# A change to a kernel

A Trainium2 kernel in Tile for eight cores. Each change is traced through the code before it is run; then its result is given, and at the end why.

## The inputs

From the reference program:

~~~python
kernel_name = 'mk_seq_postln_d2_jaxref_r8_d93e1b'
~~~

The reference program's inputs, by name, type and shape, before any split over the cores:

~~~text
L0_attn_hidden_states: bfloat16 [4, 256, 256]
L0_attn_Wq_a: bfloat16 [256, 192]
L0_attn_q_norm_w: bfloat16 [192]
L0_attn_Wq_b: bfloat16 [192, 3072]
L0_attn_Wk_rope: bfloat16 [256, 64]
L0_attn_Wkv_a: bfloat16 [256, 64]
L0_attn_kv_norm_w: bfloat16 [64]
L0_attn_Wkv_b: bfloat16 [64, 4096]
L0_attn_Wo: bfloat16 [2048, 256]
L0_ffn_gate_w: bfloat16 [16, 256]
L0_ffn_gate_up_proj: bfloat16 [16, 256, 256]
L0_ffn_down_proj: bfloat16 [16, 128, 256]
L1_attn_Wq: bfloat16 [256, 2048]
L1_attn_Wk: bfloat16 [256, 512]
L1_attn_Wv: bfloat16 [256, 512]
L1_attn_Wo: bfloat16 [2048, 256]
L1_attn_bo: bfloat16 [256]
L1_ffn_weight: bfloat16 [256, 256]
L1_ffn_bias: bfloat16 [256]
~~~

## The kernel

This version passes the check below.

~~~python
import math
import numpy as np
import ml_dtypes
import concourse.bass as bass
import concourse.tile as tile
from concourse import mybir
BF = mybir.dt.bfloat16
F16 = mybir.dt.float16
F32 = mybir.dt.float32
AF = mybir.ActivationFunctionType
ALU = mybir.AluOpType
AX = mybir.AxisListType
P = 128
ALL8 = ("core_a", "core_b", "hbm")
def input_shard_spec():
    return {
        "L0_attn_hidden_states": (("core_a", "core_b"), None, None),
        "L0_attn_Wq_b": (None, ALL8),
        "L0_attn_Wkv_b": (None, ALL8),
        "L0_attn_Wo": (ALL8, None),
    }
def _positions(par):
    return 2 * np.arange(128) + par
KPOS = (128 * np.arange(2)[:, None, None] + np.arange(2)[None, :, None] + 2 * np.arange(64)[None, None, :]).reshape(-1)
def _rope_tables():
    t = np.arange(256, dtype=np.float32)
    inv0 = (1.0 / 10000.0 ** (np.arange(0, 64, 2, dtype=np.float32) / 64)).astype(np.float32)
    f0 = inv0[:, None] * t[None, :]
    c0 = np.tile(np.cos(f0), (4, 1))
    s0 = np.tile(np.concatenate([-np.sin(f0), np.sin(f0)], 0), (2, 1))
    inv1 = (1.0 / 10000.0 ** (np.arange(0, 128, 2, dtype=np.float32) / 128)).astype(np.float32)
    f1 = np.repeat(inv1[:, None] * t[None, :], 2, axis=0)
    sign = np.where(np.arange(128) % 2 == 0, -1.0, 1.0)[:, None]
    return c0, s0, np.cos(f1), np.sin(f1) * sign
def _tables():
    c0, s0, c1, s1 = _rope_tables()
    si = np.zeros((128, 2, 16, 64))
    for l in range(2):
        for q in range(64):
            si[l * 64 + q, l, :, q] = 2.0 ** (-np.arange(1, 17) * 0.5)
    si = si.reshape(128, 2048).astype(np.float16)
    static1 = np.concatenate([c1[:, KPOS], s1[:, KPOS]], axis=1).astype(np.float16)
    dyn, late, dynb = [], [], []
    for par in range(2):
        pos = _positions(par)
        lo, hi = pos[:64], pos[64:]
        keys = np.arange(256)
        mlo = np.where(keys[None, :128] <= np.tile(lo, 2)[:, None], 0.0, -30000.0)
        mhi = np.where(keys[None, 128:] <= np.tile(hi, 2)[:, None], 0.0, -30000.0)
        k01 = np.concatenate([KPOS[:128, None] <= lo[None, :], KPOS[128:, None] <= hi[None, :]], axis=1).astype(np.float64)
        dyn.append(np.concatenate([c0[:, pos], s0[:, pos], mlo, mhi], axis=1))
        late.append(np.concatenate([c1[:, pos], s1[:, pos], k01, np.ones((128, 64))], axis=1))
        dynb.append(np.where(KPOS[None, :] <= pos[:, None], KPOS[None, :] - pos[:, None] + 0.0, -1e30))
    t0k = np.concatenate([c0, s0], axis=1).astype(np.float16)
    return t0k, static1, si, np.stack(dyn).astype(np.float16), np.stack(late).astype(np.float16), np.stack(dynb).astype(np.float32).astype(ml_dtypes.bfloat16)
def kernel(tc, ins, outs):
    nc = tc.nc
    t0k_np, s1_np, si_np, dyn_np, late_np, dynb_np = _tables()
    t0k_d = nc.inline_tensor(t0k_np, name="k_t0k")
    late_d = nc.inline_tensor(late_np, name="k_late")
    s1_d = nc.inline_tensor(s1_np, name="k_s1")
    si_d = nc.inline_tensor(si_np, name="k_si")
    dyn_d = nc.inline_tensor(dyn_np, name="k_dyn")
    dynb_d = nc.inline_tensor(dynb_np, name="k_dynb")
    W = dyn_np.shape[2]
    x_d = ins["L0_attn_hidden_states"]
    out_d = outs[0]
    from contextlib import ExitStack
    ET = mybir.EngineType
    with ExitStack() as es:
        cp = es.enter_context(tc.tile_pool(name="const", bufs=1))
        wk = es.enter_context(tc.tile_pool(name="work", bufs=2))
        ps = es.enter_context(tc.tile_pool(name="psum", bufs=2, space=bass.MemoryType.PSUM))
        pool_order = es.enter_context(ExitStack())
        pool_order.enter_context(tc.manual_schedule())
        nbufs = {"A": 2, "S": 2, "T": 2, "O": 1, "C": 1}
        def pt(tag, name, shape=None, dt=F32):
            return ps.tile(shape or [P, 512], dt, name=name, tag=tag, bufs=nbufs[tag])
        mm = nc.tensor.matmul
        T = nc.tensor.transpose
        kw = dict(skip_group_check=True)
        TT = nc.vector.tensor_tensor
        MUL, ADD = ALU.mult, ALU.add
        identb = cp.tile([P, P], BF, name="identb")
        nc.gpsimd.memset(identb[:], 0.0)
        nc.gpsimd.affine_select(
            out=identb[:], in_=identb[:], compare_op=ALU.not_equal, fill=1.0, base=0, pattern=[[-1, P]], channel_multiplier=1
        )
        mhalf = cp.tile([P, 2], F32, name="mhalf")
        nc.gpsimd.memset(mhalf[:], -0.5)
        inve = cp.tile([P, 2], F32, name="inve")
        nc.gpsimd.memset(inve[:], math.exp(-1.0))
        wall = cp.tile([96, 8, 512], F16, name="wall")
        vall = cp.tile([P, 8, 256], F16, name="vall")
        first = ExitStack()
        cc = first.enter_context(tc.collective(replica_groups=[list(range(8))], shared_outs=[wall[:], vall[:]], sems=2))
        recv, recv2 = cc.sems
        ones_row = cp.tile([1, P], BF, name="ones_row")
        nc.vector.memset(ones_row[:], 1.0)
        one1 = cp.tile([1, 1], F32, name="one1")
        nc.scalar.activation(out=one1[:], in_=ones_row[0:1, 0:1], func=AF.Exp)
        eps1 = cp.tile([P, 1], F32, name="eps1")
        junk = cp.tile([P, 512], BF, name="junk")
        nc.vector.memset(junk[:], 0.0)
        kvc = cp.tile([P, 2, 65], F16, name="kvc")
        nc.vector.memset(kvc[:, :, 64:65], 1.0)
        V1 = cp.tile([P, 2, 4, 129], F16, name="V1")
        nc.vector.memset(V1[:, :, :, 128:129], 1.0)
        comb = cp.tile([P, P], BF, name="comb")
        nc.vector.memset(comb[:], 0.0)
        c_ps = pt("C", "c_ps", [P, 512])
        mm(c_ps[:], lhsT=junk[:, 0:128], rhs=junk[:], start=True, stop=False, **kw)
        def warm(bank, n, rhs=None):
            r = junk[:, 0:256] if rhs is None else rhs
            for _ in range(n):
                mm(bank[:, 256:512], lhsT=junk[:, 0:128], rhs=r, start=(bank is not c_ps), stop=(bank is not c_ps), **kw)
        def rsqrt(dst, src, eps):
            nc.vector.tensor_scalar(out=src, in0=src, scalar1=eps, scalar2=None, op0=ADD)
            nc.gpsimd.tensor_tensor(out=dst, in0=src, in1=mhalf[:, 0 : dst.shape[1]], op=ALU.pow)
        eng = {"D": nc.vector, "G": nc.gpsimd}
        cpy = {"D": nc.vector.tensor_copy, "A": nc.scalar.copy, "G": nc.gpsimd.tensor_copy}
        wqb_s = cp.tile([96, 2, 384], BF, name="wqb_s")
        nc.sync.dma_start(out=wqb_s[:], in_=ins["L0_attn_Wq_b"][:, :].rearrange("(c p) n -> p c n", p=96))
        wkvb_s = cp.tile([64, 512], BF, name="wkvb_s")
        nc.scalar.dma_start(out=wkvb_s[:], in_=ins["L0_attn_Wkv_b"][:, :])
        x_all = cp.tile([P, 2, 256], BF, name="x_all")
        nc.sync.dma_start(out=x_all[:], in_=x_d[0].rearrange("(t p) d -> p t d", p=P))
        wqa = cp.tile([P, 2, 192], BF, name="wqa")
        nc.scalar.dma_start(out=wqa[:], in_=ins["L0_attn_Wq_a"][:, :].rearrange("(c p) n -> p c n", p=P))
        wkva = cp.tile([P, 2, 64], BF, name="wkva")
        nc.sync.dma_start(out=wkva[:], in_=ins["L0_attn_Wkv_a"][:, :].rearrange("(c p) n -> p c n", p=P))
        wo_s = cp.tile([P, 2, 256], BF, name="wo_s")
        nc.scalar.dma_start(out=wo_s[:], in_=ins["L0_attn_Wo"][:, :].rearrange("(h p) n -> p h n", p=P))
        wkr = cp.tile([P, 2, 64], BF, name="wkr")
        nc.sync.dma_start(out=wkr[:], in_=ins["L0_attn_Wk_rope"][:, :].rearrange("(c p) n -> p c n", p=P))
        qnw = cp.tile([96, 2], BF, name="qnw")
        kvw = cp.tile([P, 1], BF, name="kvw")
        tab0k_t = cp.tile([P, 512], F16, name="tab0k")
        with nc.allow_non_contiguous_dma(reason="norm weight"):
            nc.gpsimd.dma_start(out=qnw[:], in_=ins["L0_attn_q_norm_w"][:].rearrange("(c p) -> p c", p=96))
            for j in range(2):
                nc.gpsimd.dma_start(out=kvw[j * 64 : j * 64 + 64, :], in_=ins["L0_attn_kv_norm_w"][:].unsqueeze(1))
        nc.sync.dma_start(out=tab0k_t[:], in_=t0k_d[:, :])
        pid_a = nc.scalar.partition_id()
        bi_a = pid_a // 2
        dyn = cp.tile([P, W], F16, name="dyn")
        nc.scalar.dma_start(out=dyn[:], in_=dyn_d[bass.ds(pid_a % 2, 1), :, :].rearrange("a p w -> (a p) w"))
        pid_v = nc.vector.partition_id()
        par_v, bi_v = pid_v % 2, pid_v // 2
        pid = nc.partition_id(engines=[ET.SP])
        par = pid % 2
        late = cp.tile([P, 448], F16, name="late")
        tabx = dyn[:, 0:256]
        mlo, mhi = dyn[:, 256:384], dyn[:, 384:512]
        tab1 = late[:, 0:256]
        k01 = late[:, 256:448]
        tab0k = tab0k_t[:]
        iota16 = cp.tile([P, 16], F32, name="iota16")
        for e in range(16):
            nc.gpsimd.memset(iota16[:, e : e + 1], float(e))
        ident16 = cp.tile([P, P], F16, name="ident16")
        nc.vector.tensor_copy(out=ident16[:], in_=identb[:])
        ident = ident16[:]
        ident32 = cp.tile([P, P], F32, name="ident32")
        nc.vector.tensor_copy(out=ident32[:], in_=identb[:])
        scale0 = 1.0 / math.sqrt(192.0)
        warm(c_ps, 4)
        wT_ps = pt("T", "wT_ps", [P, 640], BF)
        for c in range(2):
            for j in range(2):
                T(wT_ps[:, j * 192 + c * 96 : j * 192 + c * 96 + 96], wqb_s[:, c, j * 192 : j * 192 + 128], identb[0:96, 0:96])
        for j in range(2):
            T(wT_ps[:, 384 + j * 64 : 448 + j * 64], wkvb_s[:, j * 256 : j * 256 + 128], identb[0:64, 0:64])
        for j in range(2):
            T(wT_ps[:, 512 + j * 64 : 576 + j * 64], wkvb_s[:, j * 256 + 128 : j * 256 + 256], identb[0:64, 0:64])
        wT = cp.tile([P, 640], BF, name="wT")
        nc.vector.tensor_copy(out=wT[:, 0:512], in_=wT_ps[:, 0:512])
        nc.scalar.copy(out=wT[:, 512:640], in_=wT_ps[:, 512:640])
        pay = cp.tile([96, 2, 4, 64], F16, name="pay")
        nc.vector.tensor_copy(out=pay[:, :, 2, :], in_=wqb_s[:, :, 128:192])
        nc.vector.tensor_copy(out=pay[:, :, 3, :], in_=wqb_s[:, :, 320:384])
        xT_ps = pt("S", "xT_ps", [P, 2, 2, 128], BF)
        for t in range(2):
            for c in range(2):
                T(xT_ps[:, c, t, :], x_all[:, t, c * 128 : c * 128 + 128], identb[:])
        xT = cp.tile([P, 2, 256], BF, name="xT")
        nc.scalar.copy(out=xT[:], in_=xT_ps[:].rearrange("p c t q -> p c (t q)"))
        abs_ps = pt("A", "abs_ps", [P, 2, 2, 64])
        for j in range(2):
            for c in range(2):
                mm(abs_ps[0:96, c, 1 - j, :], lhsT=wT[:, j * 192 + c * 96 : j * 192 + c * 96 + 96], rhs=wT[:, 384 + j * 64 : 448 + j * 64], start=True, stop=True)
        nc.vector.tensor_copy(out=pay[:, :, 0:2, :], in_=abs_ps[0:96])
        inc = cc.remote_dma_broadcast_einops(wall[:], pay[:].rearrange("p c a w -> p (c a w)"), remote_sem=recv, repeat="R p f -> S p R f")
        xoT = cp.tile([P, 2, 128], BF, name="xoT")
        nc.vector.tensor_copy(
            out=xoT[:].rearrange("p c (l q) -> p (c l) q", l=2),
            in_=xT[:].rearrange("p c (l q r) -> p (c l) q r", l=2, r=2)[:, :, :, bass.ds(par_v, 1)].rearrange("p m q a -> p m (q a)"),
        )
        wkr4 = cp.tile([P, 2, 2, 2, 2, 32], BF, name="wkr4")
        wkrh = wkr[:].rearrange("p c (g w) -> p c g w", g=2)
        for d in range(2):
            nc.vector.tensor_copy(out=wkr4[:, :, 0, d], in_=wkrh)
            nc.vector.tensor_copy(out=wkr4[:, :, 1, d, 0], in_=wkrh[:, :, 1])
            nc.vector.tensor_copy(out=wkr4[:, :, 1, d, 1], in_=wkrh[:, :, 0])
        kva_ps = pt("A", "kva_ps", [P, 2, 64])
        for t in range(2):
            for c in range(2):
                mm(kva_ps[:, t, :], lhsT=xT[:, c, t * 128 : t * 128 + 128], rhs=wkva[:, c, :], start=(c == 0), stop=(c == 1))
        qa_ps = pt("O", "qa_ps", [P, 192])
        for c in range(2):
            mm(qa_ps[:], lhsT=xoT[:, c, :], rhs=wqa[:, c, :], start=(c == 0), stop=(c == 1))
        kr_ps = pt("S", "kr_ps", [P, 2, 256])
        for v in range(2):
            for c in range(2):
                mm(kr_ps[:, v, :], lhsT=wkr4[:, c, v].rearrange("p d h w -> p (d h w)"), rhs=xT[:, c, :], start=(c == 0), stop=(c == 1))
        ssq = wk.tile([P, 1], F32, name="ssq")
        ssk = wk.tile([P, 2], F32, name="ssk")
        sq = wk.tile([P, 192], F32, name="sq")
        rq = wk.tile([P, 1], F32, name="rq")
        rk = wk.tile([P, 2], F32, name="rk")
        sqk = wk.tile([P, 2, 64], F32, name="sqk")
        for t in range(2):
            nc.scalar.activation(out=sqk[:, t], in_=kva_ps[:, t, :], func=AF.Square, scale=0.125, accum_out=ssk[:, t : t + 1])
        nc.scalar.activation(out=sq[:, 0:192], in_=qa_ps[:], func=AF.Square, scale=1.0 / math.sqrt(192.0), accum_out=ssq[:])
        rsqrt(rq[:], ssq[:], 1e-6)
        rsqrt(rk[:], ssk[:], 1e-6)
        qnw32 = cp.tile([96, 2], F32, name="qnw32")
        nc.vector.tensor_scalar(out=qnw32[:], in0=qnw[:], scalar1=scale0, scalar2=None, op0=MUL)
        kvw32 = cp.tile([P, 1], F32, name="kvw32")
        nc.vector.tensor_copy(out=kvw32[:], in_=kvw[:])
        vo_ps = pt("A", "vo_ps", [P, 256])
        for j in range(2):
            mm(vo_ps[j * 64 : j * 64 + 64, :], lhsT=wT[:, 512 + j * 64 : 576 + j * 64], rhs=wo_s[:, j, :], start=True, stop=True)
        qn = wk.tile([P, 192], F16, name="qn")
        nc.vector.tensor_scalar(out=qn[:], in0=qa_ps[:], scalar1=rq[:, 0:1], scalar2=None, op0=MUL)
        kt = wk.tile([P, 2, 256], F16, name="kt")
        TT(out=kt[:].rearrange("p v k -> p (v k)"), in0=kr_ps[:].rearrange("p v k -> p (v k)"), in1=tab0k, op=MUL)
        warm(c_ps, 2)
        qT_ps = pt("T", "qT_ps", [P, 2, 128], F16)
        for c in range(2):
            T(qT_ps[0:96, c, :], qn[:, c * 96 : c * 96 + 96], ident)
        qT = cp.tile([96, 2, 2, 64], F16, name="qT")
        qTf = qT[:].rearrange("p c l q -> p c (l q)")
        for c in range(2):
            nc.scalar.activation(out=qTf[:, c], in_=qT_ps[0:96, c], func=AF.Copy, scale=qnw32[:, c : c + 1])
        at_ps = c_ps[:, 0:256]
        for c in range(2):
            mm(at_ps[:, c * 128 : c * 128 + 128], lhsT=xoT[:, c, :], rhs=identb[:], start=False, stop=False, **kw)
        kvd = wk.tile([P, 2, 2, 64], F16, name="kvd")
        TT(
            out=kvd[:],
            in0=kva_ps[:].unsqueeze(2).to_broadcast([P, 2, 2, 64]),
            in1=rk[:].unsqueeze(2).unsqueeze(3).to_broadcast([P, 2, 2, 64]),
            op=MUL,
        )
        warm(c_ps, 2)
        kvT_ps = pt("T", "kvT_ps", [P, 2, 128], F16)
        for t in range(2):
            T(kvT_ps[:, t, :], kvd[:, t].rearrange("p d c -> p (d c)"), ident)
        warm(c_ps, 2)
        KE = cp.tile([P, 256], F16, name="KE")
        KO = cp.tile([P, 256], F16, name="KO")
        TT(out=KE[0:64, :], in0=kt[0:64, 0, :], in1=kt[0:64, 1, :], op=ADD)
        TT(out=KO[64:128, :], in0=kt[64:128, 0, :], in1=kt[64:128, 1, :], op=ADD)
        payv = cp.tile([P, 256], F16, name="payv")
        nc.scalar.activation(out=payv[:], in_=vo_ps[:], func=AF.Copy, scale=kvw32[:, 0:1])
        inc2 = cc.remote_dma_broadcast_einops(vall[:], payv[:], remote_sem=recv2, repeat="R p f -> S p R f")
        gup = cp.tile([P, 16, 2, 256], BF, name="gup")
        dwn = cp.tile([P, 16, 256], BF, name="dwn")
        wq1 = cp.tile([P, 2, 2048], BF, name="wq1")
        fw = cp.tile([P, 2, 256], BF, name="fw")
        nc.gpsimd.tensor_copy(out=fw[0:1, 0, 0:1], in_=payv[0:1, 0:1])
        kvTv = kvT_ps[:].rearrange("p t k -> p (t k)")
        def scaled(dst, src, sc, e):
            if e == "A":
                nc.scalar.activation(out=dst, in_=src, func=AF.Copy, scale=sc)
            else:
                nc.vector.tensor_scalar(out=dst, in0=src, scalar1=sc, scalar2=None, op0=MUL)
        def kel(e):
            scaled(KE[64:128, :], kvTv[64:128], kvw32[64:128, 0:1], e)
        def kol(e):
            scaled(KO[0:64, :], kvTv[0:64], kvw32[0:64, 0:1], e)
        def kvcc(e):
            cpy[e](out=kvc[:, :, 0:64], in_=kvd[:, :, 0, :])
        cc.wait_inc(recv, inc, acquire=[wall[:]])
        cc.wait_inc(recv2, inc2, acquire=[vall[:]])
        first.close()
        def ld(out, in_):
            nc.sync.dma_start(out=out, in_=in_)
        ld(fw[:], ins["L1_ffn_weight"][:, :].rearrange("(t p) i -> p t i", p=P))
        gw = cp.tile([16, 256], BF, name="gw")
        ld(gw[:], ins["L0_ffn_gate_w"][:, :])
        wk1 = cp.tile([P, 2, 512], BF, name="wk1")
        ld(wk1[:], ins["L1_attn_Wk"][:, :].rearrange("(c p) n -> p c n", p=P))
        for c in range(2):
            ld(wq1[:, c, :], ins["L1_attn_Wq"][c * 128 : c * 128 + 128, :])
        for e in range(0, 16, 4):
            ld(gup[:, e : e + 4], ins["L0_ffn_gate_up_proj"][e : e + 4].rearrange("e (c p) f -> p e c f", p=P))
        for e in range(0, 16, 8):
            ld(dwn[:, e : e + 8, :], ins["L0_ffn_down_proj"][e : e + 8].rearrange("e p f -> p e f"))
        wv1 = cp.tile([P, 2, 512], BF, name="wv1")
        ld(wv1[:], ins["L1_attn_Wv"][:, :].rearrange("(c p) n -> p c n", p=P))
        st1 = cp.tile([P, 512], F16, name="st1")
        ld(st1[:], s1_d[:, :])
        malb = cp.tile([P, 256], BF, name="malb")
        ld(late[:], late_d[bass.ds(par, 1), :, :].rearrange("a p w -> (a p) w"))
        ld(malb[:], dynb_d[bass.ds(par, 1), :, :].rearrange("a p w -> (a p) w"))
        SI = cp.tile([P, 2, 16, 64], F16, name="SI")
        ld(SI[:].rearrange("p l h q -> p (l h q)"), si_d[:, :])
        brow = cp.tile([1, 512], BF, name="brow")
        ld(brow[:, 0:256], ins["L1_attn_bo"][:].unsqueeze(0))
        ld(brow[:, 256:512], ins["L1_ffn_bias"][:].unsqueeze(0))
        wo1 = cp.tile([P, 16, 256], BF, name="wo1")
        ld(wo1[:], ins["L1_attn_Wo"][:, :].rearrange("(h p) n -> p h n", p=P))
        bwT = cp.tile([P, 2, 256], BF, name="bwT")
        asum = cp.tile([P, 2], F32, name="asum")
        sgn = cp.tile([P, 2, 256], BF, name="sgn")
        alp = cp.tile([P, 4], F32, name="alp")
        def pin(inst, after):
            tc.add_manual_dep(
                inst.ins, after.ins.name, mybir.DependencyInfo(mybir.DependencyClass.NoSync, mybir.DependencyReason.DATA), reason="issue order"
            )
            return inst
        def binw1():
            for t in range(2):
                nc.vector.tensor_reduce(out=asum[:, t : t + 1], in_=fw[:, t, :], axis=AX.X, op=ADD, apply_absolute_value=True)
        def binw2():
            nc.gpsimd.tensor_scalar(out=alp[:, 0:2], in0=asum[:], scalar1=2.0 / 256, scalar2=None, op0=MUL)
            nc.gpsimd.tensor_scalar(out=alp[:, 2:4], in0=asum[:], scalar1=1.0 / 256, scalar2=None, op0=MUL)
            for t in range(2):
                s01 = wk.tile([P, 256], F32, name="s01")
                nc.gpsimd.tensor_scalar(out=s01[:], in0=fw[:, t, :], scalar1=0.0, scalar2=alp[:, t : t + 1], op0=ALU.is_ge, op1=MUL)
                nc.gpsimd.tensor_scalar(out=sgn[:, t, :], in0=s01[:], scalar1=alp[:, 2 + t : 3 + t], scalar2=None, op0=ALU.subtract)
        def binw3():
            bw_ps = pt("O", "bw_ps", [P, 2, 256], BF)
            for t in range(2):
                for c in range(2):
                    T(bw_ps[:, c, t * 128 : t * 128 + 128], sgn[:, t, c * 128 : c * 128 + 128], identb[:])
            nc.scalar.copy(out=bwT[:], in_=bw_ps[:])
        wsw = cp.tile([96, 8, 2, 128], F16, name="wsw")
        wv = wall[:].rearrange("p r (c g t w) -> p (r c) g t w", c=2, g=4, t=2)
        wswv = wsw[:].rearrange("p r c (g t w) -> p (r c) g t w", g=2, t=2)
        def swap(m, e):
            for t in range(2):
                cpy[e](out=wswv[:, 4 * m : 4 * m + 4, :, t], in_=wv[:, 4 * m : 4 * m + 4, 2:4, 1 - t])
        wq1s = cp.tile([P, 2, 2048], BF, name="wq1s")
        wk1s = cp.tile([P, 2, 512], BF, name="wk1s")
        def swap1(src, dst, c, a):
            sv = src[:, c, a : a + 512].rearrange("p (w t) -> p w t", t=2)
            dv = dst[:, c, a : a + 512].rearrange("p (w t) -> p w t", t=2)
            for t in range(2):
                nc.gpsimd.tensor_copy(out=dv[:, :, t], in_=sv[:, :, 1 - t])
        bg = [(wk1, wk1s, c, 0) for c in range(2)] + [(wq1, wq1s, c, a) for c in range(2) for a in range(0, 2048, 512)]
        st = {}
        def p0r(m):
            rs_ps = pt("A", "rs_ps", [P, 2, 2, 2, 64])
            for sl in range(2):
                core = 2 * m + sl
                for c in range(2):
                    mm(rs_ps[:, 0, :, sl, :], lhsT=wall[:, core, c * 256 + 128 : c * 256 + 256], rhs=qT[:, c], start=(c == 0), stop=(c == 1))
            for sl in range(2):
                core = 2 * m + sl
                for c in range(2):
                    mm(rs_ps[:, 1, :, sl, :], lhsT=wsw[:, core, c], rhs=qT[:, c], start=(c == 0), stop=(c == 1))
            st["rs", m] = rs_ps
        def p0b(m):
            ab_ps = pt("A", "ab_ps", [P, 2, 2, 64])
            for sl in range(2):
                core = 2 * m + sl
                for c in range(2):
                    mm(ab_ps[:, :, sl, :], lhsT=wall[:, core, c * 256 : c * 256 + 128], rhs=qT[:, c], start=(c == 0), stop=(c == 1))
            st["ab", m] = ab_ps
        def rows(m):
            if ("X", m) not in st:
                st["X", m] = wk.tile([P, 2, 4, 64], F16, name="X", bufs=4)
            return st["X", m]
        def p0x(m):
            rs_ps = st["rs", m]
            t2 = wk.tile([P, 2, 2, 2, 64], F16, name="t2", bufs=4)
            TT(
                out=t2[:].rearrange("p v l s q -> p (v l) s q"),
                in0=rs_ps[:].rearrange("p v l s q -> p (v l) s q"),
                in1=tabx.rearrange("p (l q) -> p l q", l=4).unsqueeze(2).to_broadcast([P, 4, 2, 64]),
                op=MUL,
            )
            st["t2", m] = t2
        def p0e(m, e):
            cpy[e](out=rows(m)[64:128, :, 0:2, :], in_=st["ab", m][64:128])
        def p0o(m, e):
            cpy[e](out=rows(m)[0:64, :, 2:4, :], in_=st["ab", m][0:64])
        def p0y(m, e):
            t2 = st["t2", m]
            eng[e].tensor_tensor(out=rows(m)[0:64, :, 0:2, :], in0=t2[0:64, 0], in1=t2[0:64, 1], op=ADD)
        def p0z(m, e):
            t2 = st["t2", m]
            eng[e].tensor_tensor(out=rows(m)[64:128, :, 2:4, :], in0=t2[64:128, 0], in1=t2[64:128, 1], op=ADD)
        def s0m(u):
            s_ps = pt("S", "s_ps", [P, 384])
            st["s", u] = s_ps
            mm(s_ps[:, 0:128], lhsT=ident, rhs=mlo, start=True, stop=False, **kw)
            mm(s_ps[:, 256:384], lhsT=ident, rhs=mhi, start=False, stop=False, **kw)
        def s0q(u):
            m, a = u // 2, u % 2
            X, K, s_ps = rows(m), (KE, KO)[a], st["s", u]
            for l in range(2):
                mm(
                    s_ps[:, 128 * l : 128 + 256 * l],
                    lhsT=X[:, l, 2 * a : 2 * a + 2, :].rearrange("p s q -> p (s q)"),
                    rhs=K[:, 0 : 128 + 128 * l],
                    start=False,
                    stop=True,
                    **kw,
                )
        def r0(u):
            s_ps = st["s", u]
            mn = wk.tile([P, 2], F32, name="mn", bufs=8)
            nc.vector.tensor_reduce(out=mn[:, 0:1], in_=s_ps[:, 0:128], axis=AX.X, op=ALU.max, negate=True)
            nc.vector.tensor_reduce(out=mn[:, 1:2], in_=s_ps[:, 128:384], axis=AX.X, op=ALU.max, negate=True)
            st["mn", u] = mn
        def e0(u):
            s_ps, mn = st["s", u], st["mn", u]
            pr = wk.tile([P, 384], F16, name="pr", bufs=4)
            nc.scalar.activation(out=pr[:, 0:128], in_=s_ps[:, 0:128], func=AF.Exp, bias=mn[:, 0:1])
            nc.scalar.activation(out=pr[:, 128:384], in_=s_ps[:, 128:384], func=AF.Exp, bias=mn[:, 1:2])
            st["pr", u] = pr
        def t0(u):
            pr = st["pr", u]
            tp_ps = pt("T", "tp_ps", [P, 3, 128], F16)
            for i in range(3):
                T(tp_ps[:, i, :], pr[:, i * 128 : i * 128 + 128], ident)
            st["tp", u] = tp_ps
        def c0(u, e):
            pT = wk.tile([P, 3, 128], F16, name="pT", bufs=4)
            cpy[e](out=pT[:], in_=st["tp", u][:])
            st["pT", u] = pT
        def v0(u, tag):
            pT = st["pT", u]
            o_ps = pt(tag, "o_ps", [P, 2, 65])
            mm(o_ps[:, 0, :], lhsT=pT[:, 0, :], rhs=kvc[:, 0, :], start=True, stop=True)
            mm(o_ps[:, 1, :], lhsT=pT[:, 1, :], rhs=kvc[:, 0, :], start=True, stop=False)
            mm(o_ps[:, 1, :], lhsT=pT[:, 2, :], rhs=kvc[:, 1, :], start=False, stop=True)
            st["ops", u] = o_ps
        def n0a(u):
            rc = wk.tile([P, 2], F32, name="rc", bufs=8)
            nc.vector.reciprocal(out=rc[:], in_=st["ops", u][:, :, 64])
            st["rc", u] = rc
        def n0b(u, e):
            m, a = u // 2, u % 2
            if ("og", m) not in st:
                st["og", m] = wk.tile([P, 2, 2, 64], F16, name="og", bufs=4)
            og, o_ps, rc = st["og", m], st["ops", u], st["rc", u]
            if e == "A":
                for l in range(2):
                    nc.scalar.activation(out=og[:, l, a, :], in_=o_ps[:, l, 0:64], func=AF.Copy, scale=rc[:, l : l + 1])
            else:
                TT(out=og[:, :, a, :], in0=o_ps[:, :, 0:64], in1=rc[:].unsqueeze(2).to_broadcast([P, 2, 64]), op=MUL)
        def o0(m):
            og = st["og", m]
            oT_ps = pt("T", "oT_ps", [P, 2, 2, 64], F16)
            for l in range(2):
                T(oT_ps[:, l].rearrange("p s q -> p (s q)"), og[:, l].rearrange("p a c -> p (a c)"), ident)
            st["oTp", m] = oT_ps
        def o0e(m, e):
            oT = wk.tile([P, 2, 2, 64], F16, name="oT", bufs=4)
            cpy[e](out=oT[:].rearrange("p s l q -> p l s q"), in_=st["oTp", m][:])
            st["oT", m] = oT
        def w0(m):
            oT = st["oT", m]
            for s in range(2):
                mm(at_ps[:], lhsT=oT[:, s].rearrange("p l q -> p (l q)"), rhs=vall[:, 2 * m + s, :], start=False, stop=(m == 2 and s == 1), **kw)
        gwT = cp.tile([P, 2, 16], F32, name="gwT")
        def gwt():
            gwT_ps = pt("A", "gwT_ps", [P, 2, 16], BF)
            for c in range(2):
                T(gwT_ps[:, c, :], gw[:, c * 128 : c * 128 + 128], identb[0:16, 0:16])
            st["gwT"] = gwT_ps
        def gwe():
            nc.vector.tensor_copy(out=gwT[:], in_=st["gwT"][:])
        order0 = """
        swap1:D p0b1:PA kel:A kol:D p0r1:PA swap3:G p0e1:A swap0:D p0o1:A kvc:D s0m2:PS p0r0:PA
        swap2:A p0x1:D s0m1:PS p0x0:D p0y1:G p0r3:PA p0z1:D p0z0:G p0b0:PA p0x3:D s0q2:P p0o0:A
        p0y0:G r02:D p0e0:A warm2:P s0q1:P p0b3:PA p0y3:G r01:D e02:A p0r2:PA p0e3:D p0z3:G
        e01:A t02:PT p0x2:D s0m0:PS s0q0:P p0o3:A s0m7:PS c02:A r00:D p0z2:G s0q7:P v02:PT
        r07:D p0b2:PA e00:A bg0:G t01:PT n0a2:D p0e2:D e07:A warm1:P s0m3:PS n0b2:D bg1:G
        s0q3:P p0y2:D p0o2:A r03:D s0m6:PS c01:A s0q6:P t00:PT r06:D e03:A t07:PT bg2:G
        v01:PO n0a1:D e06:A c00:D warm2:P s0m5:PS n0b1:D s0q5:P bg3:G t03:PT c07:A r05:D
        s0m4:PS s0q4:P c03:A t06:PT r04:D gwt:PA bg4:G e05:A v03:PO v07:PT c06:D e04:A
        n0a7:D warm2:P v00:PS n0a3:D bg5:G t05:PT n0b7:D n0a0:D n0b3:D n0b0:A t04:PT c05:D
        v06:PS bg6:G c04:D o01:PT v05:PS n0a6:D o0e1:D v04:PO n0b6:A o00:PT n0a5:D n0a4:D
        w01:P bg7:G n0b5:D o0e0:A n0b4:D o03:PT gwe:D o02:PT o0e3:D w00:P bg8:G o0e2:D
        w03:P w02:P bg9:G
        """.split()
        fns = dict(p0r=p0r, p0b=p0b, p0x=p0x, s0m=s0m, s0q=s0q, r0=r0, e0=e0, t0=t0, n0a=n0a, o0=o0, w0=w0)
        fns["warm"] = lambda n: warm(c_ps, n)
        fns["bg"] = lambda i: swap1(*bg[i])
        picks = dict(swap=swap, p0y=p0y, p0z=p0z, p0e=p0e, p0o=p0o, c0=c0, v0=v0, n0b=n0b, o0e=o0e)
        plain = dict(gwt=gwt, gwe=gwe)
        plaine = dict(kel=kel, kol=kol, kvc=kvcc)
        def issue0(item):
            name, how = item.split(":")
            if name in plain:
                return plain[name]()
            if name in plaine:
                return plaine[name](how[-1])
            fn, arg = name[:-1], int(name[-1])
            return picks[fn](arg, how[-1]) if fn in picks else fns[fn](arg)
        for item in order0:
            issue0(item)
        def layernorm(ps_in, dst):
            bs = wk.tile([P, 6], F32, name="ln_bs")
            nc.vector.bn_stats(out=bs[:], in_=ps_in)
            mv = wk.tile([P, 2], F32, name="ln_mv")
            nc.vector.bn_aggr(out=mv[:], in_=bs[:])
            rs = wk.tile([P, 1], F32, name="ln_rs")
            rsqrt(rs[:], mv[:, 1:2], 1e-5)
            xc = wk.tile([P, 256], F32, name="ln_xc")
            nc.vector.tensor_scalar(out=xc[:], in0=ps_in, scalar1=mv[:, 0:1], scalar2=None, op0=ALU.subtract)
            for h in range(0, 256, 128):
                nc.vector.tensor_scalar(out=dst[:, h : h + 128], in0=xc[:, h : h + 128], scalar1=rs[:, 0:1], scalar2=None, op0=MUL)
        w_ps = pt("A", "w_ps")
        warm(w_ps, 9, st["oT", 2][:].rearrange("p s l q -> p (s l q)"))
        nc.scalar.activation(out=eps1[0:1, :], in_=st["oT", 2][0:1, 0, 0, 0:1], func=AF.Silu)
        x1 = cp.tile([P, 256], F32, name="x1")
        layernorm(at_ps, x1[:])
        x1h = cp.tile([P, 256], F16, name="x1h")
        nc.gpsimd.tensor_copy(out=x1h[:], in_=x1[:])
        x1Tf = cp.tile([P, 2, 128], F32, name="x1Tf")
        x1Tb = cp.tile([P, 2, 128], BF, name="x1Tb")
        for c in range(2):
            x1T_ps = pt("T", "x1T_ps", [P, 128])
            T(x1T_ps[:], x1[:, c * 128 : c * 128 + 128], ident32[:])
            x1c = (nc.vector.tensor_copy, nc.scalar.copy)[c]
            x1c(out=x1Tf[:, c], in_=x1T_ps[:])
            x1c(out=x1Tb[:, c], in_=x1Tf[:, c])
        def gu(g, tag, mid=None):
            ga = pt(tag, "ga_ps", [P, 4, 128])
            up = pt(tag, "up_ps", [P, 4, 128])
            for v, t in ((0, ga), (1, up)):
                if v and mid:
                    mid()
                for i in range(4):
                    for c in range(2):
                        st["up_i", g] = mm(t[:, i, :], lhsT=gup[:, 4 * g + i, c, v * 128 : v * 128 + 128], rhs=x1Tb[:, c, :], start=(c == 0), stop=(c == 1))
            sg = wk.tile([P, 512], BF, name="sg")
            nc.scalar.activation(out=sg[:], in_=ga[:].rearrange("p e q -> p (e q)"), func=AF.Silu)
            st["sg", g], st["up", g] = sg, up
        def sumul(g):
            su = wk.tile([P, 512], BF, name="su", bufs=4)
            TT(out=su[:], in0=st["sg", g][:], in1=st["up", g][:].rearrange("p e q -> p (e q)"), op=MUL)
            st["su", g] = su
        def cbm(g):
            cb_ps = pt("T", "cb_ps", [P, 4, 128])
            for i in range(4):
                e = 4 * g + i
                mm(cb_ps[:, i, :], lhsT=identb[:, e : e + 1].to_broadcast([P, 128]), rhs=cT[:], start=True, stop=True)
            st["cb", g] = cb_ps
        def cbe(g):
            cb_ps = st["cb", g]
            cbs = wk.tile([P, 512], BF, name="cbs")
            nc.scalar.copy(out=cbs[:], in_=cb_ps[:].rearrange("p e q -> p (e q)"))
            st["cbs", g] = cbs
        def itm(g):
            cbs = st["cbs", g]
            it = wk.tile([P, 4, 128], BF, name="it")
            TT(out=it[:].rearrange("p e q -> p (e q)"), in0=st["su", g][:], in1=cbs[:], op=MUL)
            st["it", g] = it
        def down(g):
            it = st["it", g]
            for i in range(4):
                e = 4 * g + i
                mm(y_ps[:], lhsT=it[:, i, :], rhs=dwn[:, e, :], start=(e == 0), stop=(e == 15), **kw)
        warm(w_ps, 2)
        lg_ps = pt("O", "lg_ps", [P, 16])
        for c in range(2):
            mm(lg_ps[:], lhsT=x1Tf[:, c, :], rhs=gwT[:, c, :], start=(c == 0), stop=(c == 1))
        lg = lg_ps
        gu(0, "A")
        binw1()
        m8 = wk.tile([P, 8], F32, name="m8")
        nc.vector.max(out=m8[:], in_=lg[:])
        lc = wk.tile([P, 2], F32, name="lc")
        nc.vector.tensor_scalar(out=lc[:], in0=m8[:, 0:2], scalar1=-80.0, scalar2=80.0, op0=ALU.max, op1=ALU.min)
        ee = wk.tile([P, 2], F32, name="ee")
        nc.gpsimd.tensor_tensor(out=ee[:], in0=inve[:], in1=lc[:], op=ALU.pow)
        i8 = wk.tile([P, 8], mybir.dt.uint32, name="i8")
        nc.vector.max_index(out=i8[:], in_max=m8[:], in_values=lg[:])
        if8 = wk.tile([P, 2], F32, name="if8")
        nc.vector.tensor_copy(out=if8[:], in_=i8[:, 0:2])
        oh = wk.tile([P, 2, 16], F32, name="oh")
        for k in range(2):
            nc.vector.tensor_scalar(out=oh[:, k], in0=iota16[:], scalar1=if8[:, k : k + 1], scalar2=None, op0=ALU.is_equal)
        y_ps = pt("C", "y_ps", [P, 256])
        gu(1, "S")
        sumul(0)
        sm = wk.tile([P, 1], F32, name="sm")
        nc.vector.scalar_tensor_tensor(out=sm[:], in0=ee[:, 0:1], scalar=2.0, in1=ee[:, 1:2], op0=ADD, op1=ADD)
        pe1 = wk.tile([P, 2], F32, name="pe1")
        nc.vector.tensor_scalar(out=pe1[:], in0=ee[:], scalar1=1.0, scalar2=None, op0=ADD)
        rsm = wk.tile([P, 1], F32, name="rsm")
        nc.vector.reciprocal(out=rsm[:], in_=sm[:])
        cb0 = wk.tile([P, 2, 16], F32, name="cb0")
        nc.vector.tensor_scalar(out=cb0[:, 0], in0=oh[:, 0], scalar1=pe1[:, 1:2], scalar2=None, op0=MUL)
        nc.vector.scalar_tensor_tensor(out=cb0[:, 1], in0=oh[:, 1], scalar=pe1[:, 0:1], in1=cb0[:, 0], op0=MUL, op1=ADD)
        nc.vector.tensor_scalar(out=comb[:, 0:16], in0=cb0[:, 1], scalar1=rsm[:, 0:1], scalar2=None, op0=MUL)
        gu(2, "A")
        sumul(1)
        cT_ps = pt("O", "cT_ps", [P, 128], BF)
        T(cT_ps[:], comb[:], identb[:])
        cT = cp.tile([P, 128], BF, name="cT")
        nc.scalar.copy(out=cT[:], in_=cT_ps[:])
        sumul(2)
        gu(3, "S", lambda: cbm(0))
        cbe(0)
        binw2()
        cbm(1)
        cbe(1)
        itm(0)
        sumul(3)
        cbm(2)
        cbe(2)
        itm(1)
        cbm(3)
        cbe(3)
        down(0)
        down(1)
        mm(y_ps[:], lhsT=ident, rhs=x1h[:], start=False, stop=False, **kw)
        itm(2)
        down(2)
        itm(3)
        down(3)
        nc.scalar.activation(out=eps1[0:1, :], in_=st["it", 3][0:1, 0, 0:1], func=AF.Exp)
        w_ps = pt("A", "w2_ps")
        warm(w_ps, 9, st["it", 3][:, 0:2].rearrange("p e q -> p (e q)"))
        x2 = cp.tile([P, 256], F16, name="x2")
        layernorm(y_ps[:], x2[:])
        x2T_ps = pt("T", "x2T_ps", [P, 2, 128], F16)
        for c in range(2):
            T(x2T_ps[:, c, :], x2[:, c * 128 : c * 128 + 128], ident)
        x2T = cp.tile([P, 2, 2, 64], F16, name="x2T")
        x2T_i = nc.vector.tensor_copy(out=x2T[:].rearrange("p c l q -> p c (l q)"), in_=x2T_ps[:])
        every = cp.tile([P, 8, 256], F16, name="every")
        sc1 = 1.0 / (30.0 * math.sqrt(128.0))
        K1 = cp.tile([P, 4, 256], F16, name="K1")
        def q1m(u, tag):
            q_ps = pt(tag, "q_ps", [P, 2, 2, 2, 64])
            for v in range(2):
                for i in range(2):
                    h = 2 * u + i
                    for c in range(2):
                        mm(q_ps[:, v, :, i, :], lhsT=(wq1s if v else wq1)[:, c, h * 128 : h * 128 + 128], rhs=x2T[:, c], start=(c == 0), stop=(c == 1))
            st["q", u] = q_ps
        def q1x(u):
            qs = wk.tile([P, 2, 2, 2, 64], F16, name="qs", bufs=5)
            nc.scalar.copy(out=qs[:], in_=st["q", u][:])
            st["q", u] = qs
        def q1t(u):
            q_ps = st["q", u]
            t1 = wk.tile([P, 2, 2, 2, 64], F16, name="t1", bufs=8)
            TT(
                out=t1[:].rearrange("p v l i q -> p (v l) i q"),
                in0=q_ps[:].rearrange("p v l i q -> p (v l) i q"),
                in1=tab1.rearrange("p (l q) -> p l q", l=4).unsqueeze(2).to_broadcast([P, 4, 2, 64]),
                op=MUL,
            )
            st["t1", u] = t1
        def q1a(u, e):
            t1 = st["t1", u]
            Q1 = wk.tile([P, 2, 2, 64], F16, name="Q1", bufs=8)
            eng[e].tensor_tensor(out=Q1[:], in0=t1[:, 0], in1=t1[:, 1], op=ADD)
            st["Q", u] = Q1
        def v1(t, tag):
            v_ps = pt(tag, "v_ps")
            for c in range(2):
                mm(v_ps[:], lhsT=x2g[:, c, t * 128 : t * 128 + 128], rhs=wv1[:, c, :], start=(c == 0), stop=(c == 1))
            st["v", t] = v_ps
        def v1e(t, e):
            cpy[e](out=V1[:, t, :, 0:128], in_=st["v", t][:].rearrange("p (g d) -> p g d", g=4))
        def s1a(u):
            h = 2 * u
            s_ps = pt("S", "s1_ps", [P, 384])
            for l in range(2):
                n = 128 * (l + 1)
                mm(s_ps[:, 128 * l : 128 * l + n], lhsT=SI[:, l, h : h + 2, :].rearrange("p s q -> p (s q)"), rhs=malb[:, 0:n], start=(l == 0), stop=False, **kw)
            st["s", u] = s_ps
        def s1b(u):
            g, Q1, s_ps = u // 2, st["Q", u], st["s", u]
            ks = [st["t3", 0][:, 0], st["t3", 0][:, 1]] if g == 0 else [K1[:, g]]
            for l in range(2):
                n = 128 * (l + 1)
                for kk in ks:
                    mm(s_ps[:, 128 * l : 128 * l + n], lhsT=Q1[:, l].rearrange("p s q -> p (s q)"), rhs=kk[:, 0:n], start=False, stop=True, **kw)
        def th1(u):
            th = wk.tile([P, 384], F32, name="th", bufs=6)
            nc.scalar.activation(out=th[:], in_=st["s", u][:], func=AF.Tanh, scale=sc1)
            st["th", u] = th
        def r1(u):
            th = st["th", u]
            mr = wk.tile([P, 2], F32, name="mr", bufs=8)
            nc.vector.tensor_reduce(out=mr[:, 0:1], in_=th[:, 0:128], axis=AX.X, op=ALU.max)
            nc.vector.tensor_reduce(out=mr[:, 1:2], in_=th[:, 128:384], axis=AX.X, op=ALU.max)
            st["mr", u] = mr
        def b1(u):
            mn = wk.tile([P, 2], F32, name="mn1", bufs=8)
            nc.vector.tensor_scalar(out=mn[:], in0=st["mr", u][:], scalar1=-30.0, scalar2=None, op0=MUL)
            st["mn1", u] = mn
        def e1(u):
            th, mn = st["th", u], st["mn1", u]
            pr = wk.tile([P, 384], F16, name="pr1", bufs=6)
            nc.scalar.activation(out=pr[:, 0:128], in_=th[:, 0:128], func=AF.Exp, bias=mn[:, 0:1], scale=30.0)
            nc.scalar.activation(out=pr[:, 128:384], in_=th[:, 128:384], func=AF.Exp, bias=mn[:, 1:2], scale=30.0)
            st["pr", u] = pr
        def t1s(u):
            pr = st["pr", u]
            tp_ps = pt("T", "tp1_ps", [P, 3, 128], F16)
            for i, b in enumerate((0, 2, 1)):
                T(tp_ps[:, i, :], pr[:, b * 128 : b * 128 + 128], ident)
            st["tp", u] = tp_ps
        def c1(u):
            tp_ps = st["tp", u]
            pT = wk.tile([P, 3, 128], F16, name="pT1", bufs=6)
            TT(
                out=pT[:].rearrange("p l (s q) -> p l s q", s=2),
                in0=tp_ps[:].rearrange("p l (s q) -> p l s q", s=2),
                in1=k01.rearrange("p (l q) -> p l q", l=3).unsqueeze(2).to_broadcast([P, 3, 2, 64]),
                op=MUL,
            )
            st["pT", u] = pT
        def pv1(u, tag):
            g, a = u // 2, u % 2
            pT = st["pT", u]
            o_ps = pt(tag, "o1_ps", [P, 2, 129])
            mm(o_ps[:, 0, :], lhsT=pT[:, 0, :], rhs=V1[:, 0, g, :], start=True, stop=True)
            mm(o_ps[:, 1, :], lhsT=pT[:, 2, :], rhs=V1[:, 0, g, :], start=True, stop=False)
            mm(o_ps[:, 1, :], lhsT=pT[:, 1, :], rhs=V1[:, 1, g, :], start=False, stop=True)
            st["ops", u] = o_ps
        def n1a(u):
            rc = wk.tile([P, 2], F32, name="rc1", bufs=8)
            nc.vector.reciprocal(out=rc[:], in_=st["ops", u][:, :, 128])
            st["rc", u] = rc
        def n1b(u, e):
            o1 = wk.tile([P, 2, 128], BF, name="o1", bufs=8)
            if e == "A":
                for l in range(2):
                    nc.scalar.activation(out=o1[:, l], in_=st["ops", u][:, l, 0:128], func=AF.Copy, scale=st["rc", u][:, l : l + 1])
            else:
                TT(out=o1[:], in0=st["ops", u][:, :, 0:128], in1=st["rc", u][:].unsqueeze(2).to_broadcast([P, 2, 128]), op=MUL)
            st["o", u] = o1
        def o1s(u):
            oT_ps = pt("T", "oT1_ps", [P, 2, 2, 64], BF)
            for l in range(2):
                T(oT_ps[:, l].rearrange("p s q -> p (s q)"), st["o", u][:, l, :], identb[:])
            st["oTp", u] = oT_ps
        def o1e(u, e):
            oT = wk.tile([P, 2, 2, 64], BF, name="oT1", bufs=8)
            cpy[e](out=oT[:].rearrange("p s l q -> p l s q"), in_=st["oTp", u][:])
            st["oT", u] = oT
        def w1(u):
            oT = st["oT", u]
            for i in range(2):
                mm(st["a1"], lhsT=oT[:, i].rearrange("p l q -> p (l q)"), rhs=wo1[:, 2 * u + i, :], start=False, stop=(u == 0 and i == 1), **kw)
        def a1i():
            a1_b = pt("C", "a1_ps", [P, 512])
            st["a1"] = a1_ps = a1_b[:, 0:256]
            mm(a1_b[:], lhsT=junk[:, 0:128], rhs=junk[:], start=True, stop=False, **kw)
            mm(a1_ps, lhsT=ident, rhs=x2[:], start=False, stop=False, **kw)
            mm(a1_ps, lhsT=ones_row[:], rhs=brow[:, 0:256], start=False, stop=False, **kw)
        def k1m(g, tag):
            k_ps = pt(tag, "k_ps", [P, 2, 256])
            for v in range(2):
                for c in range(2):
                    mm(k_ps[:, v, :], lhsT=(wk1s if v else wk1)[:, c, g * 128 : g * 128 + 128], rhs=x2g[:, c, :], start=(c == 0), stop=(c == 1))
            st["k", g] = k_ps
        def k1t(g):
            t3 = wk.tile([P, 2, 256], F16, name="t3", bufs=4)
            st["t3", g] = t3
            TT(out=t3[:].rearrange("p v k -> p (v k)"), in0=st["k", g][:].rearrange("p v k -> p (v k)"), in1=st1[:], op=MUL)
        def k1a(g, e):
            t3 = st["t3", g]
            eng[e].tensor_tensor(out=K1[:, g, :], in0=t3[:, 0], in1=t3[:, 1], op=ADD)
        order1 = """
        q1m5:PT q1m7:PT q1x5:A q1m2:PO q1t7:D q1m1:PT q1x2:A q1t5:D q1a7:G q1m0:PT xg:D q1x1:A
        q1t2:D q1a5:G k1m1:PA q1x0:A q1t1:D k1m3:PA q1a2:G k1t1:D s1a2:PS v10:PO k1t3:D k1a1:G
        k1m2:PA q1t0:D v1e0:A k1a3:G s1b2:P q1m3:PA k1t2:D th12:A q1a1:G s1a7:PS r12:D q1x3:A
        s1b7:P k1a2:G q1m4:PA th17:A q1t3:D s1a5:PS s1b5:P q1x4:A r17:D k1m0:PA q1a3:G th15:A
        q1a0:D s1a1:PS b17:D k1t0:D q1m6:PO e17:A s1a3:PS q1t4:D s1b1:P q1x6:A r15:D q1a4:G
        s1b3:P th11:A t1s7:PT q1t6:D v11:PT th13:A b15:D c17:D q1a6:G s1a4:PS e15:A r11:D
        s1b4:P s1a6:PS r13:D s1b6:P th14:A t1s5:PT v1e1:A a1i:PC b11:D b13:D c15:D e13:A
        r14:D pv17:PT pv15:PO s1a0:PS n1a7:D b14:D n1a5:D n1b7:D t1s3:PT e14:A n1b5:D o1s7:PT
        s1b0:P c13:D th16:A o1e7:D t1s4:PT e11:A b12:D r16:D w17:P o1s5:PT c14:D th10:A
        pv13:PS b16:D o1e5:D e12:A t1s1:PT r10:D w15:P e16:A c11:D t1s2:PT n1a3:D b10:D
        pv11:PO c12:D pv14:PS e10:A n1b3:D t1s6:PT n1a4:D c16:D o1s3:PT pv12:PS n1b4:D o1e3:A
        t1s0:PT n1a2:D n1a1:D pv16:PS n1b2:A c10:D o1s4:PT w13:P n1a6:D o1e4:A n1b6:D pv10:PS
        n1b1:A o1s2:PT w14:P n1a0:D o1e2:D o1s6:PT n1b0:A o1s1:PT o1e6:D w12:P o1e1:D o1s0:PT
        w16:P o1e0:D w11:P w10:P
        """.split()
        fns = dict(q1m=q1m, q1x=q1x, q1t=q1t, q1a=q1a, s1a=s1a, s1b=s1b, th1=th1, r1=r1, b1=b1, e1=e1, t1s=t1s, c1=c1)
        fns.update(pv1=pv1, n1a=n1a, n1b=n1b, o1s=o1s, o1e=o1e, w1=w1, k1m=k1m, k1t=k1t, k1a=k1a, v1=v1, v1e=v1e)
        picks = ("q1a", "n1b", "o1e", "k1a", "v1e", "q1m", "pv1", "k1m", "v1")
        def issue(item):
            name, how = item.split(":")
            if name == "a1i":
                return a1i()
            fn, arg = name[:-1], int(name[-1])
            fns[fn](arg, *([how[-1]] if fn in picks else []))
        with tc.collective(replica_groups=[list(range(8))], shared_outs=[every[:]], sems=1) as cc:
            (recv,) = cc.sems
            inc = cc.remote_dma_broadcast_einops(every[:], x2T[:].rearrange("p c l q -> p (c l q)"), remote_sem=recv, repeat="R p f -> S p R f")
            cut = order1.index("xg:D")
            for item in order1[:cut]:
                issue(item)
            cc.wait_inc(recv, inc, acquire=[every[:]])
        xg = cp.tile([P, 2, 2, 2, 64], F16, name="xg")
        ev = every[:].rearrange("p (a r) (c l q) -> p a r c l q", r=2, c=2, l=2)
        for c in range(2):
            bi = bi_v
            src = ev[:, bass.ds(bi, 1), :, c, :, :].rearrange("p a r l q -> p (a r) l q").rearrange("p r l q -> p l r q")
            nc.vector.tensor_copy(out=xg[:, c], in_=src)
        x2g = xg[:].rearrange("p c l r q -> p c (l r q)")
        for item in order1[cut + 1 :]:
            issue(item)
        oT7 = st["oT", 0]
        binw3()
        w_ps = pt("S", "w3_ps")
        warm(w_ps, 10, oT7[:].rearrange("p s l q -> p (s l q)"))
        x3 = cp.tile([P, 256], F16, name="x3")
        layernorm(st["a1"], x3[:])
        f_ps = pt("A", "f_ps", [P, 256])
        mm(f_ps[:], lhsT=ones_row[:], rhs=brow[:, 256:512], start=True, stop=False, **kw)
        x3T = cp.tile([P, 2, 128], F16, name="x3T")
        for c in range(2):
            x3T_ps = pt("T", "x3T_ps", [P, 128], F16)
            T(x3T_ps[:], x3[:, c * 128 : c * 128 + 128], ident)
            (nc.vector.tensor_copy, nc.scalar.copy)[c](out=x3T[:, c], in_=x3T_ps[:])
        mm(f_ps[:], lhsT=ident, rhs=x3[:], start=False, stop=False, **kw)
        for c in range(2):
            mm(f_ps[:], lhsT=x3T[:, c, :], rhs=bwT[:, c, :], start=False, stop=(c == 1), **kw)
        res = cp.tile([P, 256], BF, name="res")
        layernorm(f_ps[:], res[:])
        allres = cp.tile([P, 8, 256], BF, name="allres")
        od = out_d[:, :, :].rearrange("b (p r) d -> p b (r d)", r=2)
        av = allres[:].rearrange("p (b r) d -> p b (r d)", r=2)
        with tc.collective(replica_groups=[list(range(8))], shared_outs=[allres[:]], sems=4) as cc:
            incs = []
            for h in range(4):
                sl = slice(32 * h, 32 * h + 32)
                incs.append(cc.remote_dma_broadcast_einops(allres[sl], res[sl], remote_sem=cc.sems[h], repeat="R p f -> S p R f"))
            for h in range(4):
                sl = slice(32 * h, 32 * h + 32)
                cc.wait_inc(cc.sems[h], incs[h], acquire=[allres[sl]])
        for h in range(4):
            sl = slice(32 * h, 32 * h + 32)
            (nc.sync, nc.scalar)[h % 2].dma_start(out=od[sl], in_=av[sl])
~~~

## The check

Each version is built for the chip and then run in the instruction-level simulator with its race detector on. The run must end, and the outputs must be finite and agree with the reference within bounds. A version can fail by a data race, a semaphore race, a deadlock, NaN or inf, wrong values, a read of memory that it has not written, or a refusal by the build. The simulator fills memory that was never written with NaN and refuses most reads of bytes that still belong to an earlier tile. Tile gives a tile its slot at its first write; tiles of one tag take their slots in the order in which the code first writes them, while other ready work may be reordered; a deadlock over slots is found when the kernel is built.

## Change 1, to the kernel above

~~~diff
--- before.py
+++ after.py
@@ -115,8 +115,7 @@
             for _ in range(n):
                 mm(bank[:, 256:512], lhsT=junk[:, 0:128], rhs=r, start=(bank is not c_ps), stop=(bank is not c_ps), **kw)
         def rsqrt(dst, src, eps):
-            nc.vector.tensor_scalar(out=src, in0=src, scalar1=eps, scalar2=None, op0=ADD)
-            nc.gpsimd.tensor_tensor(out=dst, in0=src, in1=mhalf[:, 0 : dst.shape[1]], op=ALU.pow)
+            nc.gpsimd.tensor_scalar(out=dst, in0=src, scalar1=eps, scalar2=-0.5, op0=ADD, op1=ALU.pow)
         eng = {"D": nc.vector, "G": nc.gpsimd}
         cpy = {"D": nc.vector.tensor_copy, "A": nc.scalar.copy, "G": nc.gpsimd.tensor_copy}
         wqb_s = cp.tile([96, 2, 384], BF, name="wqb_s")
~~~

### Trace

1. The diff has one hunk, in `rsqrt`.
 - It removes the Vector `tensor_scalar` that added `eps` into `src` in place. It also removes the Pool `tensor_tensor` that raised `src` to the power held in `mhalf`.
 - It adds one Pool `tensor_scalar` from `src` to `dst`, with `scalar1=eps`, `scalar2=-0.5`, `op0=ADD`, `op1=ALU.pow`.
 - Buffers touched: `ssq`/`rq`, `ssk`/`rk`, and `ln_mv`/`ln_rs` in three layernorms. No PSUM, explicit semaphore, tag or shape changes.

2. Call sites and shapes. `rsqrt(rq[:], ssq[:], 1e-6)` works on [128,1] fp32. `rsqrt(rk[:], ssk[:], 1e-6)` works on [128,2] fp32. `rsqrt(rs[:], mv[:, 1:2], 1e-5)` works on one column of the [128,2] tile, giving [128,1]. Input and output shapes agree at all five executions.

3. Is the arithmetic the same? Old: s = src + eps, then s ** -0.5, with the tensor as base and `mhalf` as exponent. New: op0 gives src + eps, and op1 takes that result as its left operand and -0.5 as its right. The operand order of the two-op form can be read from `binw2`, where `op0=ALU.is_ge, op1=MUL` compares first and then multiplies by `alp`, and from `op0=ALU.subtract` with `in0=s01`, which is tensor minus scalar. So pow takes the tensor side as base. For a row with mean square 1.0, both forms give 1.000001 ** -0.5. The old form rounded the sum into an fp32 tile; any difference in the intermediate is in the last bit.

4. Could the base be zero or negative? `ssq` and `ssk` are sums of `AF.Square` results, so they are at least 0, and `mv[:, 1:2]` is a variance. With eps added the base stays positive, as before. No NaN arises from pow.

5. Is the operand placement legal? GpSimd cannot touch PSUM. `ssq`, `ssk` and `ln_mv` come from `wk`, which is SBUF, as do `rq`, `rk` and `ln_rs`. The PSUM reads stay on ScalarE (`activation` of `kva_ps` and `qa_ps`) and VectorE (`bn_stats`). That holds.

6. Is the instruction accepted on Pool? A two-op Pool `tensor_scalar` is already built: `nc.gpsimd.tensor_scalar(out=s01[:], ..., op0=ALU.is_ge, op1=MUL)`. Pool pow is also built, as `tensor_tensor(..., op=ALU.pow)` for `ee`. The combination of pow as `op1` with an immediate is not in the printed code, and the Trainium skill does not say whether it is refused. Both scalars are fp32 immediates, so the rule about two pointer scalars sharing a dtype does not arise. This place remains the residual risk.

7. Who writes `src` before the new read? `ssq` gets its value from `accum_out=ssq[:]` on ScalarE. `ssk` is written by two activations, columns 0 and 1, and the read covers both. `ln_mv` is written by `bn_aggr` on VectorE. Formerly Pool waited for the Vector add; now it waits directly on ScalarE or VectorE. Nothing is inside `tile_critical`, so these edges come from tracked accesses.

8. Does anyone rely on the in-place sum? After `rsqrt`, `ssq` and `ssk` have no reader. In `layernorm` the later Vector line reads `mv[:, 0:1]`, the mean, while only column 1 used to be altered. No consumer loses a value. That mean read and the Pool read of column 1 are both reads, so they do not conflict.

9. Slot reuse: `ln_mv` has two bufs for three layernorms. The third first write by `bn_aggr` must follow all accessors of the first tile, the Pool read included; the release depends on all accessors. In the first call the Pool result `rs` is needed before `x1`, long before the third.

10. Could queue order now deadlock? The Pool queue had one instruction at each call and still has one. The VectorE queue has one fewer. The Pool entry waits only on producers issued earlier in program order, and the old add depended on the same ones. The edge Vector-add to Pool-pow goes away and no reverse edge appears.

11. `mhalf` is now written by its memset and read by nobody. Its 8 bytes per partition remain allocated in a pool with bufs=1, so space does not move. An unread tile gives no unwritten read.

12. Weighing: no race, value change, missing writer or wait cycle follows from the trace. The riskiest new access is the Pool read of `mv[:, 1:2]` straight after `bn_aggr`, closed by the tracked write `nc.vector.bn_aggr(out=mv[:], in_=bs[:])`. What remains is a possible build refusal of pow in this form. The forecast is a pass.

Verdict before the run: it passes the check (chance of passing: 80 in 100).

### Result

The version was refused by the build.

~~~text
AssertionError: tensor_scalar on nc.gpsimd: op0=add and op1=pow must each be one of bypass, add, subtract, mult, max, min, is_equal, is_gt, is_ge, is_le, is_lt, the Pool engine's TENSOR_SCALAR op set (neuron-cc: NCC_IXCG966 "Instruction engine check failed (Pool)"; a bit-vector op pair is a Vector-engine-only form there, NCC_IBIR766). not_equal and the bit-vector ops run on nc.vector.tensor_scalar; divide, pow, mod and abs_max on neither engine's tensor_scalar
~~~

## Trying a fix

Step 6 left open what the assertion refuses: in `rsqrt`, `op1=ALU.pow` of the Pool `tensor_scalar`; pow is on neither engine's list, while `op0=ADD` is allowed. The repair must keep both operations on Pool and take pow through `tensor_tensor`, as `ee` does, with `mhalf`. No other printed `tensor_scalar` here uses pow.

~~~diff
--- before.py
+++ after.py
@@ -116,5 +116,6 @@
                 mm(bank[:, 256:512], lhsT=junk[:, 0:128], rhs=r, start=(bank is not c_ps), stop=(bank is not c_ps), **kw)
         def rsqrt(dst, src, eps):
-            nc.gpsimd.tensor_scalar(out=dst, in0=src, scalar1=eps, scalar2=-0.5, op0=ADD, op1=ALU.pow)
+            nc.gpsimd.tensor_scalar(out=dst, in0=src, scalar1=eps, scalar2=None, op0=ADD)
+            nc.gpsimd.tensor_tensor(out=dst, in0=dst, in1=mhalf[:, 0 : dst.shape[1]], op=ALU.pow)
         eng = {"D": nc.vector, "G": nc.gpsimd}
         cpy = {"D": nc.vector.tensor_copy, "A": nc.scalar.copy, "G": nc.gpsimd.tensor_copy}
~~~

Add is in the Pool set, and the `tensor_tensor` pow form was built before the change. The sum now sits in `dst`, which pow reads and overwrites at the same elements, so `src` stays untouched and the values equal the original's. Each call adds one Pool entry whose producers come earlier in the code, so no wait cycle arises; no tile is added. The remaining risk is a tracked read and write of `dst` on one engine, which is small. Chance of passing: 95 in 100.

The patched version passed the check.

The pass confirms that Pool `tensor_scalar` accepts add with an immediate and that pow builds through `tensor_tensor` on `dst`. It leaves open whether another one-instruction form exists, and the patched version was not run on a chip. The patch cures the fault. It gives up the single Pool instruction and the unread `mhalf`, while VectorE stays free of the add and `src` stays unmodified. The refusal itself did not require the add to stay on Pool, since the original Vector add also builds; only the aim of the change did. No other printed place needs mending.

## Why change 1 failed

The deciding rule is the build's: an ALU op is admitted per instruction kind and per engine, so a power accepted in one Pool instruction gives no licence in another. The rule comes from the check's message. Before the change, the constant tile `mhalf` protected these lines: it supplied -0.5 as a tensor operand. Shapes, dtypes, immediates and memory play no part.

On a chip. The build refuses this version, so no program exists and nothing reaches a chip.

The trace in hindsight. Step 6 named the right place but left it as residual risk, and step 12 forecast a pass. Its two partial precedents, a two-op Pool `tensor_scalar` with `is_ge` and MUL and pow in a Pool `tensor_tensor`, do not show that one instruction kind accepts the other's op.

The printed code pointed the other way. Every Pool `tensor_scalar` printed before the change uses only mult, `is_ge` or subtract. Every pow is a `tensor_tensor`, and the old `rsqrt` kept `mhalf`, as `ee` keeps `inve`, to supply a constant as a tensor operand. That suggests the scalar form was unavailable, though it does not prove it.

Step 3 compared values of an instruction that cannot be built. Steps 1, 2 and 9 miscount: `layernorm` is called four times (for `x1`, `x2`, `x3` and `res`), not three, so `rsqrt` executes six times, not five. Step 9's slot account leaves out the fourth call, whose `ln_mv` must wait for all accessors of the second. Step 11's 8 bytes per partition recount correctly. None of these miscounts bears on the result.

To carry over. When a change moves an ALU op into another instruction kind or onto another engine, check that op against the set allowed for that exact instruction and engine; here pow passes in the Pool `tensor_tensor` and is refused in `tensor_scalar` on either engine.
